# Reordering of the last unit's tensor-engine work, a finer split of the closing stores, and tidied constants and guards

A Trainium2 kernel in raw Bass, reviewed for correctness before it was run.

## The reference

~~~python
import numpy as np
import jax
import jax.numpy as jnp
def _softmax(x, axis=-1):
    return jax.nn.softmax(x, axis=axis)
def _gelu(x):
    return jax.nn.gelu(x, approximate=True)
def _silu(x):
    return jax.nn.silu(x)
def _sigmoid(x):
    return jax.nn.sigmoid(x)
def _layernorm(x, axis=-1, eps=1e-05):
    m = jnp.mean(x, axis=axis, keepdims=True)
    v = jnp.var(x, axis=axis, keepdims=True)
    return (x - m) / jnp.sqrt(v + eps)
def _scatter_add(tgt, idx, src, axis=0):
    return tgt.at[idx].add(src)
def _segment_sum(src, seg, n):
    return jax.ops.segment_sum(src, seg, n)
kernel_name = 'mk_xattn_seq_d1_seqx_r2_e61799'
def setup_inputs(seed: int=0):
    np.random.seed(seed)
    _w = jnp.asarray
    def _rec_inputs():
        import jax
        import jax.numpy as jnp
        _rk = jax.random.key(seed)
        x = -0.0003482 + 1 * jax.random.normal(jax.random.fold_in(_rk, 1), (2, 2048, 576), jnp.float32)
        _lenS = 2048 - jax.random.randint(jax.random.fold_in(_rk, 7), (2,), 0, max(1, 2048 // 4) + 1, jnp.int32)
        _lenS2 = 128 - jax.random.randint(jax.random.fold_in(_rk, 8), (2,), 0, max(1, 128 // 4) + 1, jnp.int32)
        _ctx_1152P = jax.random.normal(jax.random.fold_in(_rk, 11), (2, 16, 576), jnp.float32)
        _ctx_1152c = jax.random.dirichlet(jax.random.fold_in(_rk, 511), 0.3 * jnp.ones((16,), jnp.float32), (2, 128))
        _ctx_1152t = jnp.einsum('bsk,bkd->bsd', _ctx_1152c, _ctx_1152P)
        _ctx_1152t = _ctx_1152t * jax.lax.rsqrt(jnp.mean(jnp.square(_ctx_1152t)) + 1e-12) * 0.953939
        ctx_1152 = -0.000348611 + 1.00001 * (_ctx_1152t + 0.3 * jax.random.normal(jax.random.fold_in(_rk, 611), (2, 128, 576), jnp.float32))
        return (x, ctx_1152)
    x, ctx_1152 = _rec_inputs()
    def _L0_xattn_setup():
        import jax, jax.numpy as jnp
        import numpy as np
        HEADS = 16
        NUM_VIP = 136
        VIP_SCALE = 1.0
        def _heads(x, h):
            b, s, d = x.shape
            return x.reshape(b, s, h, d // h).transpose(0, 2, 1, 3)
        def _sdpa(q, k, v):
            scale = 1.0 / jnp.sqrt(jnp.asarray(q.shape[-1], q.dtype))
            scores = jnp.einsum('bhqd,bhkd->bhqk', q, k) * scale
            attn = jax.nn.softmax(scores, axis=-1)
            return jnp.einsum('bhqk,bhkd->bhqd', attn, v)
        key = jax.random.key(seed)
        ks = jax.random.split(key, 9)
        d = 576
        w = 0.02
        return {'hidden_states': jax.random.normal(ks[0], (2, 4096, d), jnp.float32), 'encoder_hidden_states': jax.random.normal(ks[1], (2, 286, d), jnp.float32), 'Wq': jax.random.normal(ks[2], (d, d), jnp.float32) * w, 'Wk': jax.random.normal(ks[3], (d, d), jnp.float32) * w, 'Wv': jax.random.normal(ks[4], (d, d), jnp.float32) * w, 'Wo': jax.random.normal(ks[5], (d, d), jnp.float32) * w, 'Wk_vip': jax.random.normal(ks[6], (d, d), jnp.float32) * w, 'Wv_vip': jax.random.normal(ks[7], (d, d), jnp.float32) * w, 'Wo_vip': jax.random.normal(ks[8], (d, d), jnp.float32) * w}
    _L0_xattn_all = _L0_xattn_setup()
    _L0_xattn_in = {k: v for k, v in _L0_xattn_all.items() if k in ('Wq', 'Wk', 'Wv', 'Wo', 'Wk_vip', 'Wv_vip', 'Wo_vip')}
    del _L0_xattn_all
    return {'x': x, 'ctx_1152': ctx_1152, 'L0_xattn_Wq': _L0_xattn_in['Wq'], 'L0_xattn_Wk': _L0_xattn_in['Wk'], 'L0_xattn_Wv': _L0_xattn_in['Wv'], 'L0_xattn_Wo': _L0_xattn_in['Wo'], 'L0_xattn_Wk_vip': _L0_xattn_in['Wk_vip'], 'L0_xattn_Wv_vip': _L0_xattn_in['Wv_vip'], 'L0_xattn_Wo_vip': _L0_xattn_in['Wo_vip']}
def reference(x, ctx_1152, L0_xattn_Wq, L0_xattn_Wk, L0_xattn_Wv, L0_xattn_Wo, L0_xattn_Wk_vip, L0_xattn_Wv_vip, L0_xattn_Wo_vip):
    import jax
    import jax.numpy as jnp
    def _L0_xattn_ref(hidden_states, encoder_hidden_states, Wq, Wk, Wv, Wo, Wk_vip, Wv_vip, Wo_vip):
        import jax, jax.numpy as jnp
        import numpy as np
        HEADS = 16
        NUM_VIP = 136
        VIP_SCALE = 1.0
        def _heads(x, h):
            b, s, d = x.shape
            return x.reshape(b, s, h, d // h).transpose(0, 2, 1, 3)
        def _sdpa(q, k, v):
            scale = 1.0 / jnp.sqrt(jnp.asarray(q.shape[-1], q.dtype))
            scores = jnp.einsum('bhqd,bhkd->bhqk', q, k) * scale
            attn = jax.nn.softmax(scores, axis=-1)
            return jnp.einsum('bhqk,bhkd->bhqd', attn, v)
        residual = hidden_states
        b, sq, d = hidden_states.shape
        seq = encoder_hidden_states.shape[1]
        end_pos = seq - NUM_VIP
        enc = encoder_hidden_states[:, :end_pos, :]
        vip = encoder_hidden_states[:, end_pos:, :]
        lin = lambda x, W: jnp.einsum('bsd,ed->bse', x, W)
        q = _heads(lin(hidden_states, Wq), HEADS)
        k = _heads(lin(enc, Wk), HEADS)
        v = _heads(lin(enc, Wv), HEADS)
        kv = _heads(lin(vip, Wk_vip), HEADS)
        vv = _heads(lin(vip, Wv_vip), HEADS)
        out = _sdpa(q, k, v).transpose(0, 2, 1, 3).reshape(b, sq, d)
        vip_out = _sdpa(q, kv, vv).transpose(0, 2, 1, 3).reshape(b, sq, d)
        out = lin(out, Wo)
        vip_out = lin(vip_out, Wo_vip)
        return out + VIP_SCALE * vip_out + residual
    x = _L0_xattn_ref(x, ctx_1152, L0_xattn_Wq, L0_xattn_Wk, L0_xattn_Wv, L0_xattn_Wo, L0_xattn_Wk_vip, L0_xattn_Wv_vip, L0_xattn_Wo_vip)
    return x
_drawn_inputs = setup_inputs
def setup_inputs(seed=0):
    import zlib
    import numpy as np
    out = dict(_drawn_inputs(seed))
    spreads = {}
    factors = {'L0_xattn_Wq': 3.091, 'L0_xattn_Wk': 5.936, 'L0_xattn_Wk_vip': 3.674}
    for name, (base, spread) in spreads.items():
        noise = np.random.default_rng([zlib.crc32(name.encode()), seed]).standard_normal(out[name].shape)
        drawn = base * np.exp(spread * noise) if base else spread * noise
        out[name] = jnp.asarray(drawn.astype(out[name].dtype))
    for name, factor in factors.items():
        out[name] = (out[name] * factor).astype(out[name].dtype)
    return out
~~~

## The kernel before

This version passed the check below.

Parts that the change does not touch are left out, as marked.

~~~python
from contextlib import ExitStack
import numpy as np
import concourse.bass as bass
from concourse import mybir
F32 = mybir.dt.float32
F32R = mybir.dt.float32r
ALU = mybir.AluOpType
ACT = mybir.ActivationFunctionType
AX = mybir.AxisListType
NUM_VIP = 136
HEADS = 16
P = 128
TOK = 256
BLK = TOK // P
BATCHES = 2
PARTS = 3
CHUNKS = 5
SHARED = 4
VCOLS = 64
def channel_order(head_dim):
    order, sizes = [], []
    for c in range(CHUNKS):
        rows = [head_dim * (PARTS * c + a) + d for a in range(PARTS) for d in range(head_dim)]
        if c < SHARED:
            rows += [head_dim * (HEADS - 1) + SHARED * r + c for r in range(head_dim // SHARED)]
        order += rows
        sizes.append(len(rows))
    return order, sizes
def output_order(head_dim):
    main = [head_dim * h + d for h in range(HEADS) for d in range(32)]
    return main + [head_dim * h + d for h in range(HEADS) for d in range(32, head_dim)]
def build(nc, dram, out):
    D = dram["wq"].shape[0]
    S = dram["x"].shape[1]
    HD = D // HEADS
    KEYS = dram["ctx"].shape[1] // BATCHES
    ENC = (KEYS - NUM_VIP) % KEYS
    VIP = KEYS - ENC
    STEPS = S // TOK
    FULL = D // P
    REST = D - FULL * P
    KC = FULL + 1
    HALF = D // 2
    SCALE = float(HD) ** -0.5
    _, SIZES = channel_order(HD)
    STARTS = [sum(SIZES[:c]) for c in range(CHUNKS)]
    WIDE = max(SIZES)
    LASTR = HD // SHARED
    QROWS = 3 * HD + 4
    MAXROW = 3 * HD
    TAIL = HD - 32
    ONB = HEADS * 32
    VIPCOL = ONB + 2 * HEADS * TAIL
    ONW = VIPCOL + HEADS * VIP
    PAIRS = HEADS // 2
    RING = 3
    VW_PARTS = [[g * HALF // P + i for i in range(((g + 1) * HALF - 1) // P - g * HALF // P + 1)] for g in range(2)]
    VW_AT = [0, len(VW_PARTS[0])]
    VROWS = P // 2
    assert REST == 64 == HEADS * TAIL and ONW == 6 * P and KEYS == P and HEADS * VIP == P
    assert HD + VIP + 2 <= VCOLS and QROWS <= P and sum(SIZES) == D
    def words(ap):
        return ap.bitcast(F32)
    with ExitStack() as ctx:
        def sem(name):
            return ctx.enter_context(nc.semaphore(name))
        def sb(name, shape, dt=F32, stack=ctx):
            return stack.enter_context(nc.sbuf_tensor(name, shape, dt))
        wq_hi = sb("wq_hi", [P, KC, D], F32R)
        wq_lo = sb("wq_lo", [P, KC, D], F32R)
        wo_hi = sb("wo_hi", [P, KC, D], F32R)
        wo_lo = sb("wo_lo", [P, KC, D], F32R)
        vw_hi = sb("vw_hi", [P, BATCHES, D], F32R)
        vw_lo = sb("vw_lo", [P, BATCHES, D], F32R)
        k_diag = sb("k_diag", [WIDE, BATCHES, CHUNKS, PARTS, KEYS], F32R)
        k_pack = sb("k_pack", [QROWS, HEADS, BATCHES, KEYS], F32R)
        v_ext = sb("v_ext", [KEYS, BATCHES, HEADS, VCOLS])
        ident = sb("ident", [P, P])
        x_raw = sb("x_raw", [P, BATCHES, KC, TOK])
        x_hi = sb("x_hi", [P, KC, TOK], F32R)
        x_lo = sb("x_lo", [P, FULL, TOK], F32R)
        q_hi = sb("q_hi", [WIDE, CHUNKS, TOK], F32R)
        q_lo = sb("q_lo", [WIDE, CHUNKS, TOK], F32R)
        q_pack = sb("q_pack", [WIDE, BATCHES, HEADS, TOK], F32R)
        k_hi = q_pack[:, 1, 0:CHUNKS, :]
        k_lo = q_pack[:, 1, CHUNKS:2 * CHUNKS, :]
        neg_max = sb("neg_max", [P, BLK, 2, HEADS])
        nm_hi = sb("nm_hi", [2 * HEADS, TOK], F32R)
        nm_lo = sb("nm_lo", [2 * HEADS, TOK], F32R)
        r_sums = sb("r_sums", [P, BLK, HEADS, 2])
        with ExitStack() as early:
            def st(name, shape, dt=F32):
                return sb(name, shape, dt, early)
            raw_a = st("raw_a", [P, KC, D])
            ctx_t = st("ctx_t", [P, KC, BATCHES * KEYS])
            k_raw = st("k_raw", [WIDE, CHUNKS, BATCHES, KEYS])
            vv_t = st("vv_t", [P, KC, BATCHES, VIP])
            raw_b = st("raw_b", [P, KC, D])
            raw_c = st("raw_c", [P, KC, D])
            vv_diag = st("vv_diag", [P, sum(map(len, VW_PARTS)), BATCHES, PAIRS, VIP])
            vip_raw = vv_diag[0:BATCHES * VIP].rearrange("p b c h k -> p (b c h k)")[:, 0:D]
            mask_part = st("mask_part", [P, PARTS])
            mask_head = st("mask_head", [P, KC, HEADS])
            marks_raw = st("marks_raw", [4, KEYS])
            marks = st("marks", [4, KEYS], F32R)
# ... lines 106 to 111 left out
        y = sb("y", [P, BLK, D])
        ld_keys = [sem(f"ld_keys{kk}") for kk in range(KC)]
        (ld_ident, ld_wkv, ld_wv, ld_wvv, ld_wov, ld_wo, ld_wq, ld_small, vext_zero, vext_const, ktext_ps, ktext_rdy,
         kvip_ps, kvip_raw, kvip_turned, kraw_rdy, khi_rdy, klo_rdy, marks_rdy, kpacked, kdiag0_rdy, kdiag1_rdy,
         kraw_zero, v_ps, v_rdy, vvip_ps, vvip_raw, vvip_turned, vv_rdy, diag_rdy, vw_ps, vwhi_rdy, vwlo_rdy, wqhi_rdy,
         wqlo_rdy, wohi_rdy, wolo_rdy, wqlo_last) = (
            sem(n) for n in ("ld_ident", "ld_wkv", "ld_wv", "ld_wvv", "ld_wov", "ld_wo", "ld_wq", "ld_small",
                             "vext_zero", "vext_const", "ktext_ps", "ktext_rdy", "kvip_ps", "kvip_raw", "kvip_turned",
                             "kraw_rdy", "khi_rdy", "klo_rdy", "marks_rdy", "kpacked", "kdiag0_rdy", "kdiag1_rdy",
                             "kraw_zero", "v_ps", "v_rdy", "vvip_ps", "vvip_raw", "vvip_turned", "vv_rdy",
                             "diag_rdy", "vw_ps", "vwhi_rdy", "vwlo_rdy", "wqhi_rdy", "wqlo_rdy", "wohi_rdy",
                             "wolo_rdy", "wqlo_last"))
        x_in = [sem(f"x_in{b}") for b in range(BATCHES)]
# ... lines 125 to 127 left out
        (xhi_rdy, xlo_main, xlo_rdy, q_ps, qhi_rdy, qlo_rdy, guide_ps, guide_max, nmt_ps, nmhi_rdy, nmlo_rdy, s_ps, p_rdy,
         pv_ps, sums_rdy, on_rdy, ot_ps, othi_rdy, otlo_rdy, y_ps, y_rdy, res_in, y_out) = (
            sem(n) for n in ("xhi_rdy", "xlo_main", "xlo_rdy", "q_ps", "qhi_rdy", "qlo_rdy", "guide_ps", "guide_max", "nmt_ps",
                             "nmhi_rdy", "nmlo_rdy", "s_ps", "p_rdy", "pv_ps", "sums_rdy", "on_rdy", "ot_ps",
                             "othi_rdy", "otlo_rdy", "y_ps", "y_rdy", "res_in", "y_out"))
        def ps(name, shape):
            return ctx.enter_context(nc.psum_tensor(name, shape, F32))
        s_bank = [ps(f"s_bank{i}", [P, 2, TOK]) for i in range(2)]
        v_bank = [ps(f"v_bank{t}", [P, PAIRS, VCOLS]) for t in range(BLK)]
        q_bank = [ps(f"q_bank{i}", [P, 512]) for i in range(2)]
        o_bank = [ps(f"o_bank{i}", [P, 512]) for i in range(2)]
# ... lines 139 to 148 left out
        def size(kk):
            return P if kk < FULL else REST
        SMALLS = 4
        KPACKS = 3 * (PARTS + 1) + 1
        PACKS = 3 * PARTS
        MAXES = 2
        JOBS = CHUNKS * BLK
        x_src = dram["xt"]
        r_src = dram["x"].rearrange("b (j t p) e -> b j p t e", t=BLK, p=P)
        y_dst = out.rearrange("b (j t p) e -> b j p t e", t=BLK, p=P)
        def reach(eng, s, count):
            if not (isinstance(count, int) and count <= 0):
                eng.wait_ge(s, count)
        def steps(eng, step):
            step(0, False)
            with eng.Fori(1, STEPS - 1) as j:
                step(j, False)
            step(STEPS - 1, True)
        def next_unit(j, b):
            return (j, 1) if b == 0 else (j + 1, 0)
        def last_unit(j, b):
            return (j, 0) if b == 1 else (j - 1, 1)
        def has_last(j, b):
            return b == 1 or not (isinstance(j, int) and j == 0)
        END = (STEPS - 1, BATCHES - 1)
        @block.sync
        def _(sp):
            def load_x(j, b):
                src = x_src[BATCHES * j + b] if isinstance(j, int) else x_src[bass.ds(BATCHES * j + b, 1)].rearrange("o c n -> (o c) n")
                sp.dma_start(x_raw[:, b, 0:FULL, :], src[0:FULL * P].rearrange("(c p) n -> p c n", p=P)).then_inc(x_in[b], 16)
                for half in range(2):
                    sp.dma_start(x_raw[half * REST:(half + 1) * REST, b, FULL, :], src[FULL * P:D]).then_inc(x_in[b], 16)
            def pack(j, b):
                u = BATCHES * j + b
# ... lines 183 to 199 left out
            def load_residual(j, b):
                if isinstance(j, int) and j == 0 and b == 0:
                    sp.wait_ge(vw_ps, 4)
                reach(sp, y_rdy, 4 * (BATCHES * j + b))
                src = r_src[b, j] if isinstance(j, int) else r_src[b, bass.ds(j, 1)].rearrange("o p t e -> (o p) t e")
                sp.dma_start(resid[:], src).then_inc(res_in, 16)
            def store(j, b):
                sp.wait_ge(y_rdy, 4 * (BATCHES * j + b + 1))
                dst = y_dst[b, j] if isinstance(j, int) else y_dst[b, bass.ds(j, 1)].rearrange("o p t e -> (o p) t e")
                sp.dma_start(dst, y[:]).then_inc(y_out, 16)
            def unit(j, b, last):
                u = BATCHES * j + b
                if not last:
                    sp.wait_ge(xlo_rdy, u + 1)
                    load_x(j + 1, b)
                if has_last(j, b):
                    load_residual(*last_unit(j, b))
                nj, nb = next_unit(j, b)
                if not (last and b == 1):
                    pack(nj, nb)
                    bring_max(nj, nb)
                if has_last(j, b):
                    store(*last_unit(j, b))
            def load(name, dst, landed, twice=False):
                w = dram[name]
                sp.dma_start(dst[:, 0:FULL, :], w[0:FULL * P, :].rearrange("(c p) n -> p c n", p=P)).then_inc(landed, 16)
                for half in range(1 + twice):
                    sp.dma_start(dst[half * REST:(half + 1) * REST, FULL, :], w[FULL * P:D, :]).then_inc(landed, 16)
            for kk in range(KC):
                rows, at = size(kk), kk * P
                sp.dma_start(ctx_t[0:rows, kk], dram["ctx"][at:at + rows, :]).then_inc(ld_keys[kk], 16)
                sp.dma_start(raw_a[0:rows, kk], dram["wk"][at:at + rows, :]).then_inc(ld_keys[kk], 16)
            load("wkv", raw_b, ld_wkv)
            sp.dma_start(ident[:], dram["ident"]).then_inc(ld_ident, 16)
            load_x(0, 0)
            load("wq", raw_c, ld_wq, twice=True)
            sp.dma_start(mask_part[:], dram["mask_part"]).then_inc(ld_small, 16)
            sp.dma_start(mask_head[:], dram["mask_head"]).then_inc(ld_small, 16)
            sp.dma_start(marks_raw[:], dram["marks"]).then_inc(ld_small, 16)
            sp.dma_start(v_const[:], dram["v_const"]).then_inc(ld_small, 16)
            sp.wait_ge(wqhi_rdy, KC)
            sp.wait_ge(wqlo_rdy, KC - 1)
            sp.wait_ge(wqlo_last, 1)
            load("wv", raw_c, ld_wv)
            sp.wait_ge(ktext_ps, CHUNKS)
            load("wvv", raw_a, ld_wvv)
            load_x(0, 1)
            sp.wait_ge(khi_rdy, 1)
            sp.wait_ge(klo_rdy, 1)
            for row, src in ((0, k_hi), (HD, k_hi), (2 * HD, k_lo)):
                for a in range(PARTS):
                    sp.dma_start(words(k_pack[row:row + HD, a:a + PARTS * (CHUNKS - 1) + 1:PARTS].rearrange("p h b k -> p h (b k)")),
                                 words(src[a * HD:(a + 1) * HD, :, :])).then_inc(kpacked, 16)
                sp.dma_start(words(k_pack[row:row + HD, HEADS - 1].rearrange("p b k -> p (b k)")),
                             words(src[PARTS * HD:PARTS * HD + LASTR, 0:SHARED, :])).then_inc(kpacked, 16)
            sp.wait_ge(marks_rdy, 1)
            sp.dma_start(words(k_pack[MAXROW:MAXROW + 4].rearrange("p h b k -> p (h b) k")),
                         words(marks[:])[:, None, :].to_broadcast([4, HEADS * BATCHES, KEYS])).then_inc(kpacked, 16)
            pack(0, 0)
            bring_max(0, 0)
            load("wov", raw_b, ld_wov)
            sp.wait_ge(v_ps, 4)
            load("wo", raw_c, ld_wo, twice=True)
            def step(j, last):
                for b in range(BATCHES):
                    unit(j, b, last)
            steps(sp, step)
            load_residual(*END)
            for t in range(BLK):
                sp.wait_ge(y_rdy, 4 * BATCHES * STEPS - 2 * (BLK - 1 - t))
                sp.dma_start(y_dst[END[1], END[0], :, t], y[:, t]).then_inc(y_out, 16)
            sp.wait_ge(y_out, 16 * (BATCHES * STEPS + BLK - 1))
        @block.tensor
        def _(pe):
            def queries(j, b, c):
                u = BATCHES * j + b
                if c == 0:
                    pe.wait_ge(xlo_rdy, u + 1)
                if c < 2:
                    reach(pe, guide_max, JOBS * u)
                else:
                    pe.wait_ge(qlo_rdy, CHUNKS * u + c - 1)
                m, at, bank = SIZES[c], STARTS[c], q_bank[c % 2]
                terms = []
                for kk in range(FULL):
                    terms += [(wq_hi, x_hi, kk, P), (wq_hi, x_lo, kk, P), (wq_lo, x_hi, kk, P)]
                terms += [(wq_hi, x_hi, FULL, P), (wq_lo, x_hi, FULL, REST)]
                for n, (w, x, kk, k) in enumerate(terms):
                    if isinstance(u, int) and u == 0 and c == 0 and w is wq_hi and x is x_hi:
                        pe.wait_ge(*((wqlo_last, 1) if kk == FULL else (wqlo_rdy, kk + 1)))
                    mm = pe.matmul(bank[0:m, 0:TOK], w[0:k, kk, at:at + m], x[0:k, kk, :],
                                   start=(n == 0), stop=(n == len(terms) - 1))
                mm.then_inc(q_ps, 1)
            def guide(j, b, i):
                u = BATCHES * j + b
                c, t = i // BLK, i % BLK
                if i < 2:
                    pe.wait_ge(qlo_rdy, CHUNKS * u + 4 + i)
                else:
                    pe.wait_ge(guide_max, JOBS * u + i - 1)
                bank = q_bank[(i + 1) % 2]
                mm = pe.matmul(bank[:, 0:PARTS * KEYS], q_hi[0:SIZES[c], c, t * P:(t + 1) * P],
                               k_diag[0:SIZES[c], b, c, :, :], start=True, stop=True)
                if c == CHUNKS - 1:
                    pe.wait_ge(last_packed[b], 16 * 3 * (j + 1))
                    mm = pe.matmul(bank[:, PARTS * KEYS:512], q_pack[0:MAXROW, b, HEADS - 1, t * P:(t + 1) * P],
                                   k_pack[0:MAXROW, HEADS - 1, b, :], start=True, stop=True)
                mm.then_inc(guide_ps, 1)
            def turn_max(j, b):
                u = BATCHES * j + b
                pe.wait_ge(guide_max, JOBS * (u + 1))
                reach(pe, p_rdy, PAIRS * u - 1)
                for t in range(BLK):
                    mm = pe.transpose(s_bank[0][0:2 * HEADS, 0, t * P:(t + 1) * P],
                                      neg_max[:, t].rearrange("p g h -> p (g h)"), ident[:])
                mm.then_inc(nmt_ps, 1)
            def scores(j, b, k):
                u = BATCHES * j + b
                if k == 0:
                    pe.wait_ge(packed[b], 16 * PACKS * (j + 1))
                    pe.wait_ge(max_in[b], 16 * MAXES * (j + 1))
                reach(pe, p_rdy, PAIRS * u + k - 1)
                for a in range(2):
                    mm = pe.matmul(s_bank[k % 2][:, a, :], k_pack[:, 2 * k + a, b, :], q_pack[0:QROWS, b, 2 * k + a, :],
                                   start=True, stop=True)
                mm.then_inc(s_ps, 1)
            def values(j, b, k):
                u = BATCHES * j + b
                pe.wait_ge(p_rdy, PAIRS * u + k + 1)
                if k % (PAIRS // 2) == 0:
                    reach(pe, on_rdy, 2 * BLK * u + BLK * (k // (PAIRS // 2)))
                for t in range(BLK):
                    for a in range(2):
                        h = 2 * k + a
                        mm = pe.matmul(v_bank[t][:, h % PAIRS, :], probs[:, k % RING, a, t * P:(t + 1) * P],
                                       v_ext[:, b, h, :], start=True, stop=True)
                mm.then_inc(pv_ps, 1)
            def turn_o(j, b, t, end=False):
                u = BATCHES * j + b
                pe.wait_ge(on_rdy, 2 * BLK * u + BLK + t + 1)
                for half, chunks in enumerate((range(4), range(4, 6))):
                    if isinstance(u, int) and u == 0 and t == 0:
                        pe.wait_ge(vwlo_rdy, 3 + half)
                    elif not end and t == 0:
                        reach(pe, y_rdy, 4 * u - 1 + half)
                    elif not end:
                        pe.wait_ge(otlo_rdy, 4 * u + 1 + half)
                    bank = turn_bank[t, end][half]
                    for c in chunks:
                        mm = pe.transpose(bank[:, (c % 4) * P:(c % 4 + 1) * P], o_norm[:, t, c * P:(c + 1) * P], ident[:])
                    mm.then_inc(ot_ps, 1)
            def output(j, b, t, n, between=None, end=False):
                u = BATCHES * j + b
                if isinstance(u, int) and u == 0 and t == 0 and n == 0:
                    pe.wait_ge(wolo_rdy, KC)
                    pe.wait_ge(vwlo_rdy, 4)
                if end and n == 0:
                    pe.wait_ge(otlo_rdy, 4 * u + 2 * (t + 1))
                if end and t == 0:
                    pe.wait_ge(y_rdy, 4 * u - 1 + n)
                elif not end and t == 0:
                    pe.wait_ge(otlo_rdy, 4 * u + 3 + n)
                elif not end:
                    pe.wait_ge(y_rdy, 4 * u + 1 + n)
                cols = slice(n * HALF, (n + 1) * HALF)
                terms = []
                for c in range(FULL):
                    terms += [(ot_hi, wo_hi[:, c, cols], c, P), (ot_lo, wo_hi[:, c, cols], c, P), (ot_hi, wo_lo[:, c, cols], c, P)]
                terms += [(ot_hi, wo_hi[:, FULL, cols], FULL, P), (ot_hi, wo_lo[0:REST, FULL, cols], FULL, REST)]
                terms += [(ot_hi, vw_hi[:, b, cols], 5, P), (ot_lo, vw_hi[:, b, cols], 5, P), (ot_hi, vw_lo[:, b, cols], 5, P)]
                for i, (o, w, c, k) in enumerate(terms):
                    mm = pe.matmul(out_bank[t, end][n][:, 0:HALF], o[0:k, t, c, :], w, start=(i == 0), stop=(i == len(terms) - 1))
                    if between is not None and i == len(terms) // 2:
                        between()
                mm.then_inc(y_ps, 1)
            def unit(j, b, last):
                nj, nb = next_unit(j, b)
                more, before = not (last and b == 1), has_last(j, b)
                def last_output(g, between=None):
                    if before:
                        output(*last_unit(j, b), g // 2, g % 2, between)
                    else:
                        vip_weights(g // 2, g % 2, between)
                def last_turn(t):
                    if before:
                        turn_o(*last_unit(j, b), t)
                if not more:
                    last_turn(0)
                    scores(j, b, 0)
                    scores(j, b, 1)
                    values(j, b, 0)
                    last_turn(1)
                    values(j, b, 1)
                    scores(j, b, 2)
                    scores(j, b, 3)
                    last_output(0)
                    values(j, b, 2)
                    scores(j, b, 4)
                    values(j, b, 3)
                    scores(j, b, 5)
                    last_output(1)
                    for k in range(4, 6):
                        values(j, b, k)
                        scores(j, b, k + 2)
                    for k in range(6, 8):
                        values(j, b, k)
                    for t in range(BLK):
                        last_output(2 + t)
                        turn_o(j, b, t, end=True)
                    for t in range(BLK):
                        for n in range(2):
                            output(j, b, t, n, end=True)
                    return
                queries(nj, nb, 0)
                if not before:
                    pe.wait_ge(vvip_raw, 2)
                    turn_vip(v_flat[0], [(e * P, size(e)) for e in range(KC)], vvip_turned)
                last_turn(0)
                scores(j, b, 0)
                scores(j, b, 1)
                queries(nj, nb, 1)
                if not before:
                    pe.wait_ge(v_rdy, 4)
                    pe.wait_ge(vext_const, 1)
                    pe.wait_ge(vv_rdy, 2)
                values(j, b, 0)
                last_turn(1)
                values(j, b, 1)
                for k in (2, 3):
                    scores(j, b, k)
                    queries(nj, nb, k)
                    values(j, b, k)
                scores(j, b, 4)
                queries(nj, nb, 4)
                scores(j, b, 5)
                if b == 0 and isinstance(j, int) and j == 0:
                    pe.wait_ge(kdiag1_rdy, PARTS)
                guide(nj, nb, 0)
                last_output(0, between=lambda: guide(nj, nb, 1))
                guide(nj, nb, 2)
                values(j, b, 4)
                guide(nj, nb, 3)
                scores(j, b, 6)
                guide(nj, nb, 4)
                values(j, b, 5)
                guide(nj, nb, 5)
                last_output(1, between=lambda: guide(nj, nb, 6))
                guide(nj, nb, 7)
                guide(nj, nb, 8)
                scores(j, b, 7)
                values(j, b, 6)
                guide(nj, nb, 9)
                values(j, b, 7)
                turn_max(nj, nb)
                last_output(2)
                last_output(3)
            def text_keys(c, kk):
                m, at = SIZES[c], STARTS[c]
                mm = pe.matmul(key_bank[c][0:m, 0:BATCHES * ENC], raw_a[0:size(kk), kk, at:at + m],
                               ctx_t[0:size(kk), kk, 0:BATCHES * ENC], start=(kk == 0), stop=(kk == KC - 1))
                if kk == KC - 1:
                    mm.then_inc(ktext_ps, 1)
            def vip_rows(bank, w, n, made, between=None):
                for kk in range(KC):
                    if between is not None and kk == KC // 2 + 1:
                        between()
                    mm = pe.matmul(bank[0:BATCHES * VIP, 0:HALF], ctx_t[0:size(kk), kk, BATCHES * ENC:],
                                   w[0:size(kk), kk, n * HALF:(n + 1) * HALF], start=(kk == 0), stop=(kk == KC - 1))
                mm.then_inc(made, 1)
            def turn_vip(bank, chunks, turned):
                n = BATCHES * VIP
                for i, (at, m) in enumerate(chunks):
                    mm = pe.transpose(bank[0:m, i * n:(i + 1) * n], vip_raw[:, at:at + m], ident[0:n, 0:n])
                mm.then_inc(turned, 1)
            def text_values(b, n):
                for kk in range(KC):
                    mm = pe.matmul(value_bank[2 * b + n][0:ENC, 0:HALF], ctx_t[0:size(kk), kk, b * ENC:(b + 1) * ENC],
                                   raw_c[0:size(kk), kk, n * HALF:(n + 1) * HALF], start=(kk == 0), stop=(kk == KC - 1))
                mm.then_inc(v_ps, 1)
            def vip_weights(g, n, between=None):
                if g == 0 and n == 0:
                    pe.wait_ge(diag_rdy, len(VW_PARTS[0] + VW_PARTS[1]) * BATCHES)
                    pe.wait_ge(ld_wov, 32)
                    pe.wait_ge(v_rdy, 2)
                if g == 1:
                    pe.wait_ge(vwlo_rdy, n + 1)
                for i, e in enumerate(VW_PARTS[g]):
                    if between is not None and i == 1:
                        between()
                    mm = pe.matmul(o_bank[n][:, 0:HALF], vv_diag[0:size(e), VW_AT[g] + i].rearrange("p b h k -> p (b h k)"),
                                   raw_b[0:size(e), e, n * HALF:(n + 1) * HALF], start=(i == 0), stop=(e == VW_PARTS[g][-1]))
                mm.then_inc(vw_ps, 1)
            for kk in range(KC):
                pe.wait_ge(ld_keys[kk], 32)
                for c in range(CHUNKS):
# ... lines 495 to 525 left out
        def _(pool):
            def split_x(j, b):
                u = BATCHES * j + b
                pool.wait_ge(xhi_rdy, u + 1)
                nc.gpsimd.tensor_tensor(x_lo[:], x_raw[:, b, 0:FULL], x_hi[:, 0:FULL], ALU.subtract).then_inc(xlo_main, 1)
                pool.wait_ge(xlo_main, u + 1)
                nc.gpsimd.tensor_tensor(x_hi[REST:P, FULL], x_raw[REST:P, b, FULL], x_hi[REST:P, FULL],
                                        ALU.subtract).then_inc(xlo_rdy, 1)
                pool.wait_ge(xlo_rdy, u + 1)
            nc.gpsimd.memset(v_ext[:], 0.0).then_inc(vext_zero, 1)
            split_x(0, 0)
            pool.wait_ge(wqhi_rdy, KC)
            nc.gpsimd.tensor_tensor(wq_lo[:, FULL], raw_c[:, FULL], wq_hi[:, FULL], ALU.subtract).then_inc(wqlo_last, 1)
            pool.wait_ge(ld_small, 16 * SMALLS)
            pool.wait_ge(vext_zero, 1)
# ... lines 541 to 548 left out
            for g in range(2):
                for i, e in enumerate(VW_PARTS[g]):
                    for place in range(BATCHES):
                        m = size(e)
                        nc.gpsimd.tensor_tensor(vv_diag[0:m, VW_AT[g] + i, place],
                                                vv_t[0:m, e, place ^ g, None, :].to_broadcast([m, PAIRS, VIP]),
                                                mask_head[0:m, e, g * PAIRS:(g + 1) * PAIRS, None].to_broadcast([m, PAIRS, VIP]),
                                                ALU.mult).then_inc(diag_rdy, 1)
            split_x(1, 0)
            for c in range(KC):
                pool.wait_ge(wohi_rdy, c + 1)
                nc.gpsimd.tensor_tensor(wo_lo[:, c], raw_c[:, c], wo_hi[:, c], ALU.subtract).then_inc(wolo_rdy, 1)
            def step(j, last):
                for b in range(BATCHES):
                    if not last and not (isinstance(j, int) and j == 0 and b == 0):
                        split_x(j + 1, b)
            steps(pool, step)
        @block.scalar
        def _(act):
# ... lines 568 to 584 left out
            def exponentials(j, b, k):
                u = BATCHES * j + b
                act.wait_ge(s_ps, PAIRS * u + k + 1)
                reach(act, pv_ps, PAIRS * u + k + 1 - RING)
                nc.scalar.activation(probs[:, k % RING], s_bank[k % 2][:], ACT.Exp, scale=SCALE).then_inc(p_rdy, 1)
            def turned(j, b, t, half, end=False):
# ... lines 591 to 599 left out
            def vip_weights(g, n):
                act.wait_ge(vw_ps, 2 * g + n + 1)
                for place in range(BATCHES):
                    rows, cols = slice(place * VROWS, (place + 1) * VROWS), slice(n * HALF, (n + 1) * HALF)
                    copy = nc.scalar.copy(vw_hi[rows, place ^ g, cols], o_bank[n][rows, 0:HALF])
                copy.then_inc(vwhi_rdy, 1)
            def unit(j, b, last):
                nj, nb = next_unit(j, b)
                more = not (last and b == 1)
                before = has_last(j, b)
                def next_queries(c):
                    if more:
                        queries(nj, nb, c)
                def last_turned(t):
                    if before:
                        turned(*last_unit(j, b), t, 0)
                        turned(*last_unit(j, b), t, 1)
# ... lines 617 to 622 left out
                for k in (2, 3, 4):
                    exponentials(j, b, k)
                    next_queries(k)
                    if not before and k > 2:
                        split_wo(k - 3)
                exponentials(j, b, 5)
                if not last:
                    split_x(j + 1, b)
                if not before:
                    vip_weights(0, 0)
                    split_wo(2)
                exponentials(j, b, 6)
                if not before:
                    vip_weights(0, 1)
                    split_wo(3)
                exponentials(j, b, 7)
                if more:
                    split_max(nj, nb)
                if not before:
                    vip_weights(1, 0)
                    split_wo(4)
                    vip_weights(1, 1)
            split_x(0, 0)
            act.wait_ge(ld_wq, 48)
            for kk in range(KC):
                nc.scalar.copy(wq_hi[:, kk], raw_c[:, kk]).then_inc(wqhi_rdy, 1)
            queries(0, 0, 0)
# ... lines 650 to 657 left out
            for b in range(BATCHES):
                for n in range(2):
                    act.wait_ge(v_ps, 2 * b + n + 1)
                    nc.scalar.copy(v_ext[0:ENC, b, n * PAIRS:(n + 1) * PAIRS, 0:HD],
                                   value_bank[2 * b + n][0:ENC, 0:HALF].rearrange("p (h d) -> p h d", d=HD)).then_inc(v_rdy, 1)
                    if b == 0 and n == 1:
                        split_x(0, 1)
# ... lines 665 to 673 left out
        def _(dve):
# ... lines 675 to 694 left out
            def divide(j, b, half, t):
# ... lines 696 to 698 left out
                if t == 0:
                    dve.wait_ge(pv_ps, PAIRS * u + (half + 1) * PAIRS // 2)
                if half == 0 and t == 0:
                    reach(dve, ot_ps, 4 * u)
                bank = v_bank[t]
                nc.vector.reciprocal(r_sums[:, t, h0:hz, :], bank[:, :, HD + VIP:HD + VIP + 2]).then_inc(sums_rdy, 1)
                dve.wait_ge(sums_rdy, n + 1)
                enc = r_sums[:, t, h0:hz, 0:1]
# ... lines 707 to 714 left out
                nc.vector.tensor_tensor(o_norm[:, t, VIPCOL:ONW].rearrange("p (h k) -> p h k", k=VIP)[:, v0:v0 + PAIRS],
                                        bank[:, :, HD:HD + VIP], vip.to_broadcast([P, PAIRS, VIP]), ALU.mult).then_inc(on_rdy, 1)
            def turned(j, b, t, half, end=False):
                u = BATCHES * j + b
# ... lines 719 to 727 left out
            def output(j, b, t, n, end=False):
# ... lines 729 to 733 left out
                cols = slice(n * HALF, (n + 1) * HALF)
                nc.vector.tensor_tensor(y[:, t, cols], out_bank[t, end][n][:, 0:HALF], resid[:, t, cols], ALU.add).then_inc(y_rdy, 1)
            def unit(j, b, last):
                nj, nb = next_unit(j, b)
# ... lines 738 to 785 left out
            def vip_rows(bank, n, made, copied):
                dve.wait_ge(made, n + 1)
                nc.vector.tensor_copy(vip_raw[:, n * HALF:(n + 1) * HALF], bank[0:BATCHES * VIP, 0:HALF]).then_inc(copied, 1)
            def vip_keys():
                dve.wait_ge(kvip_turned, 1)
# ... lines 791 to 796 left out
            def split_wq(kk):
                dve.wait_ge(wqhi_rdy, kk + 1)
                nc.vector.tensor_tensor(wq_lo[:, kk], raw_c[:, kk], wq_hi[:, kk], ALU.subtract).then_inc(wqlo_rdy, 1)
            def vip_weights(g, n):
                dve.wait_ge(vwhi_rdy, 2 * g + n + 1)
# ... lines 802 to 831 left out
            n = FULL * BATCHES * VIP
            nc.vector.tensor_copy(vv_t[:, 0:FULL], v_flat[0][:, 0:n].rearrange("p (c b k) -> p c b k", c=FULL, b=BATCHES)).then_inc(vv_rdy, 1)
            nc.vector.tensor_copy(vv_t[0:REST, FULL], v_flat[0][0:REST, n:n + BATCHES * VIP].rearrange("p (b k) -> p b k", b=BATCHES)).then_inc(vv_rdy, 1)
            def step(j, last):
                for b in range(BATCHES):
                    unit(j, b, last)
            steps(dve, step)
def kernel(x, ctx_1152, L0_xattn_Wq, L0_xattn_Wk, L0_xattn_Wv, L0_xattn_Wo, L0_xattn_Wk_vip, L0_xattn_Wv_vip,
# ... lines 840 to 843 left out
    B, S, D = x.shape
# ... lines 845 to 849 left out
    c = np.ascontiguousarray
    def turned(w, rows=slice(None), cols=slice(None)):
        return c(np.asarray(w).T[rows][:, cols])
    mask_part = np.zeros((P, PARTS), np.float32)
# ... lines 854 to 881 left out
    dram = {n: nc.dram_tensor(f"in_{n}", a.shape, F32, kind="ExternalInput").ap() for n, a in arrays.items()}
    out = nc.dram_tensor("out", (B, S, D), F32, kind="ExternalOutput").ap()
# ... lines 884 to 887 left out
~~~

## The change

The revision shortens the tail of the attention kernel. In the final unit `scores(0)` and `scores(1)` go to the tensor engine before the previous unit's first transposes. The closing store is cut from one DMA per token block into one per block and column half, so each half leaves as soon as its residual add is done. Several constants and one guard are rewritten in clearer but equivalent forms, with an added assert.

~~~diff
--- before.py
+++ after.py
@@ -53,12 +53,13 @@
     VIPCOL = ONB + 2 * HEADS * TAIL
     ONW = VIPCOL + HEADS * VIP
     PAIRS = HEADS // 2
     RING = 3
-    VW_PARTS = [[g * HALF // P + i for i in range(((g + 1) * HALF - 1) // P - g * HALF // P + 1)] for g in range(2)]
+    VW_PARTS = [list(range(g * HALF // P, ((g + 1) * HALF - 1) // P + 1)) for g in range(2)]
     VW_AT = [0, len(VW_PARTS[0])]
-    VROWS = P // 2
+    VROWS = PAIRS * VIP
     assert REST == 64 == HEADS * TAIL and ONW == 6 * P and KEYS == P and HEADS * VIP == P
+    assert 2 * VROWS == P and PAIRS * 2 == HEADS
     assert HD + VIP + 2 <= VCOLS and QROWS <= P and sum(SIZES) == D
     def words(ap):
         return ap.bitcast(F32)
     with ExitStack() as ctx:
@@ -237,9 +238,9 @@
             sp.dma_start(mask_head[:], dram["mask_head"]).then_inc(ld_small, 16)
             sp.dma_start(marks_raw[:], dram["marks"]).then_inc(ld_small, 16)
             sp.dma_start(v_const[:], dram["v_const"]).then_inc(ld_small, 16)
             sp.wait_ge(wqhi_rdy, KC)
-            sp.wait_ge(wqlo_rdy, KC - 1)
+            sp.wait_ge(wqlo_rdy, FULL)
             sp.wait_ge(wqlo_last, 1)
             load("wv", raw_c, ld_wv)
             sp.wait_ge(ktext_ps, CHUNKS)
             load("wvv", raw_a, ld_wvv)
@@ -265,11 +266,13 @@
                     unit(j, b, last)
             steps(sp, step)
             load_residual(*END)
             for t in range(BLK):
-                sp.wait_ge(y_rdy, 4 * BATCHES * STEPS - 2 * (BLK - 1 - t))
-                sp.dma_start(y_dst[END[1], END[0], :, t], y[:, t]).then_inc(y_out, 16)
-            sp.wait_ge(y_out, 16 * (BATCHES * STEPS + BLK - 1))
+                for n in range(2):
+                    sp.wait_ge(y_rdy, 4 * (BATCHES * STEPS - 1) + 2 * t + n + 1)
+                    cols = slice(n * HALF, (n + 1) * HALF)
+                    sp.dma_start(y_dst[END[1], END[0], :, t, cols], y[:, t, cols]).then_inc(y_out, 16)
+            sp.wait_ge(y_out, 16 * (BATCHES * STEPS + 3))
         @block.tensor
         def _(pe):
             def queries(j, b, c):
                 u = BATCHES * j + b
@@ -383,11 +386,11 @@
                 def last_turn(t):
                     if before:
                         turn_o(*last_unit(j, b), t)
                 if not more:
-                    last_turn(0)
                     scores(j, b, 0)
                     scores(j, b, 1)
+                    last_turn(0)
                     values(j, b, 0)
                     last_turn(1)
                     values(j, b, 1)
                     scores(j, b, 2)
@@ -431,9 +434,9 @@
                     values(j, b, k)
                 scores(j, b, 4)
                 queries(nj, nb, 4)
                 scores(j, b, 5)
-                if b == 0 and isinstance(j, int) and j == 0:
+                if not before:
                     pe.wait_ge(kdiag1_rdy, PARTS)
                 guide(nj, nb, 0)
                 last_output(0, between=lambda: guide(nj, nb, 1))
                 guide(nj, nb, 2)
~~~

## The check

The check is the build for the chip, then a run in the instruction-level simulator with its race detector on. The run must end, and the outputs must be finite and agree with the reference within bounds. The ways it can end:

A. it passes
B. a data race: two accesses to the same memory (SBUF, PSUM or DRAM) that nothing orders, a PSUM bank conflict among them
C. a semaphore race: a wait that different increments can meet, or an increment or clear that is not ordered with a wait and can change what the wait sees
D. deadlock or hang: instructions wait on each other for ever, whether the build finds the cycle, the simulator stops, or the run times out
E. NaN or inf turns up in an output or on the way
F. wrong values: finite, but they differ from the reference by more than the check allows
G. a read of memory that was never written or still holds another tile's data, or an access out of bounds
H. the build refuses the kernel: no space, an operand or instruction that the hardware rules do not allow, or a check of the builder such as low-precision accumulation
I. the chip stops the program with an error

## The review, before the run

Sizes: D=576, HALF=288, S=2048, STEPS=8, BATCHES·STEPS=16 units, KEYS=128, ENC=120, VIP=8, PAIRS=8, FULL=4, KC=5.

**Rewritten constants and guard.**
- `VW_PARTS` gives [0,1,2] and [2,3,4] in both forms.
- `VROWS = PAIRS * VIP` is 64, the old `P // 2`. Both new asserts hold.
- `sp.wait_ge(wqlo_rdy, FULL)` waits for 4, as `KC - 1` did.
- `not before` expands to b ≠ 1, j an int and j equal to 0. That is the old condition, so the `kdiag1_rdy` wait stays at the same single place.

**Moved `last_turn(0)`: deadlock.** In the final unit (u=15) PE now issues `scores(0)`, `scores(1)`, then `turn_o` of unit 14, t=0.
- The risk is a score wait that depends, through another engine, on that transpose.
- `scores(0)` waits on `packed[1]`, `max_in[1]` and p_rdy ≥ 8·15−1 = 119. `scores(1)` waits on p_rdy ≥ 120. Both p_rdy counts come from unit 14's exponentials.
- SP issues `pack` and `bring_max` for unit 15 inside its unit 14, before `store` of unit 13. The `load_residual` ahead of them needs only y_rdy ≥ 4·13, the outputs through unit 12.
- ACT runs `split_max(nj, nb)` in unit 14 under `if more`. The low half on DVE must likewise be in an earlier unit, because no next unit exists in the last one. The transposes of unit 14 are consumed only in unit 15's body. No cycle forms.
- If ACT evacuates the transposes before exponential 0, PE still reaches `turn_o` without needing exponentials 0 or 1. If ACT does the exponentials first, both scores are already issued. `values(0)`, the first PE step needing p_rdy ≥ 121, follows `turn_o`.

**Moved `last_turn(0)`: PSUM.**
- `scores(0)` overwrites `s_bank[0]`. Exponential 6 of unit 14 is covered by p_rdy ≥ 119, and the readers of the turned maxima by `max_in`.
- `scores(1)` overwrites `s_bank[1]`, covered by p_rdy ≥ 120.
- Neither relies on the waits inside `turn_o`: unit 0 has no previous unit and runs the same scores without it.
- The y_rdy waits 4u−1+half in `turn_o` match the output bank pair, so the regular transposes should not touch the score banks. The table itself is not shown.
- The DVE divide waits `ot_ps` ≥ 4·15. Both `last_turn` calls still precede `values(1)`, so that wait is met.

**Closing stores.**
- The new waits are 4·15+2t+n+1 = 61, 62, 63, 64. The old ones were 62 and 64.
- They need DVE to finish the halves in (t, n) order. PE increments `y_ps` in that order (`for t … for n … output(j, b, t, n, end=True)`), and the regular path relies on n=0 before n=1 through `y_rdy, 4 * u + 1 + n`. DVE's tail loop is not shown; this is the place that deserves the least trust. If the order differed, a store would race with the add into `y`.
- A store reads `y[:, t, cols]` while DVE may write the other half, which is disjoint bytes. The DRAM destinations are disjoint columns with interleaved rows. The already accepted `k_pack` DMAs also write interleaved, unordered slices.
- `y_out`: fifteen ordinary stores plus four make 19, and the wait is 16·(16+3) = 304. All increments are required, so the full-count rule of the Trainium skill, "DMA: Bandwidth & Descriptors", holds.
- DVE must wait for the earlier store before overwriting `y`, and the new stores start only after y_rdy ≥ 61. With that wait at the unit's first add, the extra increments cannot satisfy it early.

**Shapes and numerics.** Source and destination are both [128, 288] F32. Both sides are in range, with runs of 1152 bytes. No arithmetic, dtype or accumulation flag changes, and no new buffer or uninitialised read appears.

Chances: A 94%, B 2%, C 1%, D 1.5%, E 0.2%, F 0.5%, G 0.3%, H 0.4%, I 0.1%.

Forecast: A

## The result

The version passed the check.

## Which parts matter

Each of these was run through the same check:

- the change without its part at lines 57 to 61 (from `VW_PARTS = [[g * HALF // P + i for i in range(((g + 1) * HALF - 1) // `) of the kernel before: passed the check
- the change without its part at lines 241 to 241 (from `sp.wait_ge(wqlo_rdy, KC - 1)`) of the kernel before: passed the check
- the change without its part at lines 269 to 271 (from `sp.wait_ge(y_rdy, 4 * BATCHES * STEPS - 2 * (BLK - 1 - t))`) of the kernel before: passed the check

## Why

**Which trip the move touches.** `steps` runs trip 0, a `Fori(1, STEPS - 1)` loop and trip 7. `more` is false only for `last and b == 1`, so the moved lines run once, in unit u = 15. They are in all four passing runs shown for the changed code. The change without the move was not run, nor was it without the rewritten guard.

**Why PE does not hang at the moved scores.** In code order, `scores(j, b, 0)` and `scores(j, b, 1)` now stand before `last_turn(0)`.
- Their `p_rdy` waits are `PAIRS * u + k - 1`, which is 119 and 120. Those counts are exponentials 6 and 7 of unit 14.
- The packed queries and maxima come from `pack(nj, nb)` and `bring_max(nj, nb)`, which SP issues in its unit 14. The `load_residual` ahead of them asks for y_rdy ≥ 52 only.
- The visible waits therefore need nothing from the transposes that now follow.

The margin is one step. `scores(j, b, 2)` needs p_rdy ≥ 121, and so does `values(j, b, 0)`; count 121 is exponential 0 of unit 15. Suppose either stood before `last_turn(0)`, and ACT evacuated those transposes ahead of exponential 0. PE would then wait for an exponential queued behind ACT's wait on `ot_ps`, with the transposes still behind PE's wait. ACT's order there is left out above, and such a placement was not run.

**Score banks.** Exponential 6 read `s_bank[0]` and exponential 7 read `s_bank[1]`, so counts 119 and 120 release them. `turn_max` also wrote `s_bank[0]` for unit 15; `max_in[b]` is the visible wait standing after its readers. The waits inside `bring_max` are left out.

The moved `turn_o` keeps its own guards: on_rdy ≥ 59, then y_rdy ≥ 55 and 56. Middle units run the same transposes ahead of `scores(j, b, 0)` and its `p_rdy` wait, so they do not depend on that wait. `turn_bank` itself is left out.

**Closing stores.** `sp.wait_ge(y_rdy, 4 * (BATCHES * STEPS - 1) + 2 * t + n + 1)` gives 61, 62, 63 and 64. The old waits, 62 and 64, needed the two blocks in order. The new ones also need n = 0 before n = 1 inside a block. PE's closing loop raises `y_ps` in (t, n) order, and `output` on DVE raises `y_rdy` once per half. A DVE tail in another order would let a store read a half before its add. DVE's closing loop is left out, but the race detector raised no objection.

Each store reads and writes only its own `cols`, 288 columns on each side.

**Final wait.** Units 0 to 14 are stored inside the trips, which is 15 stores. With four closing ones the total is 19·16 = 304, exactly `16 * (BATCHES * STEPS + 3)`. The old total was 17·16 = 272. Keeping 272 beside four stores would let SP pass its last wait with two stores' worth of increments outstanding (not run). The changed version without this part, with two stores and 272, also passed, so either consistent set holds.

**Equivalent rewrites.** `VW_PARTS` is [0, 1, 2] and [2, 3, 4] in both forms. `VROWS` stays 64, and `FULL` equals `KC - 1`, which is 4. Leaving out the constants, or the `wqlo_rdy` line, also passed. `not before` expands to b = 0 with an integer j = 0, because a loop register makes `has_last` true. The `kdiag1_rdy` wait is therefore emitted in the same place.

**Not settled.** No run shows whether the move or the finer stores save time. The left-out waits in `pack` and `bring_max`, the left-out lines of the ACT and DVE unit bodies and the bank tables are supported only by the passing runs.

## On a chip

No run on a chip is shown, so neither the gain in time nor the behaviour under the chip's own engine timing is established. The Trainium skill's page "PSUM — Partial Sum Buffer" says that two engines in one bank and quadrant at once raise an error, or return wrong data without one near the edge of the overlap; the code's semaphores are meant to exclude this, but the bank tables are left out above.

## The review in hindsight

The forecast was right. The deciding step was working out the waits of the moved scores: "`scores(0)` waits on `packed[1]`, `max_in[1]` and p_rdy ≥ 8·15−1 = 119. `scores(1)` waits on p_rdy ≥ 120. Both p_rdy counts come from unit 14's exponentials." It then tried two orders on ACT and noted that the first PE step needing 121 still follows `turn_o`. That ruled out a deadlock on the visible waits; the waits inside `pack` and `bring_max` are left out, and DVE's share of the maxima was inferred.

The store count was also settled with numbers: nineteen stores against a wait of 304. The review saw that the new waits add a dependence on the order of the two halves, and said that DVE's tail was not visible.

One supporting argument is weak: "Neither relies on the waits inside `turn_o`: unit 0 has no previous unit and runs the same scores without it." In unit 0 the counts are −1 and 0, which `reach` skips, so no earlier exponential is being protected there. Unit 0's `scores(0)` and `scores(1)` say nothing about reuse of the score banks after exponentials. The waits of 119 and 120 and `max_in`, given just before, carry the point.

## What to carry to other kernels

When work on an in-order engine is moved ahead of other work, compute each moved wait's count and find which unit produces it; check that no producer needs, directly or through other waits, the work now behind it. When one store is split into several, recompute both the waits that release each piece and the final total. Check as well whether the finer waits assume an order of the producer's increments that the coarser ones did not.
